# A change to a kernel

A Trainium2 kernel in raw Bass. Each change is traced through the code before it is run; then its result is given, and at the end why.

## The inputs

The reference program's inputs, by name, type and shape:

~~~text
x: float32 [4, 512, 512]
ctx_1024: float32 [4, 512, 256]
L0_attn_w_qkv: float32 [512, 1536]
L0_attn_w_o: float32 [512, 512]
L0_xattn_in_proj_w: float32 [512, 256]
L0_xattn_conv_w: float32 [512, 4]
L0_xattn_conv_b: float32 [512]
L0_xattn_x_proj_w: float32 [48, 512]
L0_xattn_dt_proj_w: float32 [512, 16]
L0_xattn_dt_proj_b: float32 [512]
L0_xattn_A_log: float32 [512, 16]
L0_xattn_D: float32 [512]
L0_ffn_w_fc: float32 [2048, 512]
L0_ffn_w_proj: float32 [512, 2048]
~~~

## The kernel

This version passes the check below. Parts that the changes do not touch are left out, as marked.

~~~python
from contextlib import ExitStack
import concourse.bass as bass
from concourse import mybir
F32 = mybir.dt.float32
F32R = mybir.dt.float32r
BF16 = mybir.dt.bfloat16
ALU = mybir.AluOpType
ACT = mybir.ActivationFunctionType
AX = mybir.AxisListType
P = 128
B, L, DM = 4, 512, 512
NH, HD = 16, 32
HALF = HD // 2
DC, DS, DR, TAPS = 256, 16, 16, 4
FF = 4 * DM
LT = L // P
ET = DM // P
KD = DM // P
KC = DC // P
FT = FF // P
EPS = 1e-5
EPS_Q = 1e-6
Q_B = 128.0
MASKED = -1e30
SLOTS = B * 8
CH = 256
# ... lines 27 to 88 stand in the diff
 'xc': [-17.4],
 'xt': [-1.6],
# ... lines 91 to 99 left out
def schedule():
    out = []
    def add(start, times, name=lambda kind, n: (kind, n)):
        for kind, at in times.items():
            out.extend((start + t, (kind, *name(kind, n))) for n, t in enumerate(at))
# ... lines 105 to 109 left out
    for s in range(SLOTS):
        start = SLOT * s
        add(start, {k: v for k, v in ATTN.items() if s or k != "stack"},
            lambda kind, n: (s, n) if kind in ("s", "e", "t") else (s,))
# ... lines 114 to 137 stand in the diff
        'dt': 0.2,
# ... lines 139 to 151 stand in the diff
        'ot': 0},
 'act': {'ln1b': 0.8,
         'inproj': 1.8,
         'xproj': 2.8,
         'ct': 3,
         'dt': 1,
# ... lines 158 to 164 stand in the diff
         'pv': 1,
         'ot': 1},
 'dve': {'s': 1,
         'ln1b': -0.8,
# ... lines 169 to 178 stand in the diff
         'proj': 5.9,
         'ln1a': -0.2,
         'ln2a': 0,
         'xa': -1,
# ... lines 183 to 197 stand in the diff
        at = {item: n for n, item in enumerate(items)}
        for kind in {item[0] for item in items}:
# ... lines 200 to 219 left out
def chunk_uses():
    holds, number, last = [], {}, {}
    for item in ORDER["pe"]:
        kind, *a = item
        if kind not in ("rot", "v", "wo"):
            continue
        key = (kind, a[0], a[1])
        if key not in number:
            number[key] = len(holds)
            holds.append(a[1] + {"rot": 0, "v": 4, "wo": 6}[kind])
        last[number[key]] = item
    return holds, number, last
# ... lines 232 to 246 stand in the diff
    return sum(x[0] == kind for x in items[:items.index(item)])
def layer_kernel(nc, t_in, out):
    sems = {}
    with ExitStack() as ctx:
        base = [(nc.sbuf_base + 31) // 32 * 32]
        def sb(name, shape, dt=F32):
            size = 4 if dt in (F32, F32R) else 2
            n = size
            for d in shape[1:]:
                n *= d
            at = base[0]
            base[0] += (n + 31) // 32 * 32
            assert base[0] <= nc.sbuf_usable_end, (name, base[0], nc.sbuf_usable_end)
            return nc.alloc_sbuf_tensor_at(name, shape, dt, offset=at)
        def sem(name):
            sems[name] = ctx.enter_context(nc.semaphore(name))
            return sems[name]
        ident = sb("ident", [P, P])
        ones = sb("ones", [P, P])
        neg_half = sb("neg_half", [P, 4])
# ... lines 267 to 277 left out
        a_neg = sb("a_neg", [P, ET, DS])
# ... lines 279 to 297 stand in the diff
        gam = sb("gam", [P, 2])
# ... lines 299 to 303 left out
        fh = sb("fh", [P, 4, 16])
# ... lines 305 to 315 left out
        late = base[0]
        base[0] = early
        raw = [sb("raw_fc", [P, 4, FF])]
        base[0] = early
# ... lines 320 to 356 stand in the diff
        const_in = {group: sem(f"const_in_{group}") for group in ("basic", "inproj", "rotary", "scan")}
# ... lines 358 to 361 left out
        bc_in = [sem(f"bc_in{i}") for i in range(BC_RING)]
# ... lines 363 to 369 stand in the diff
        da_zero = sem("da_zero")
        m_full = sem("m_full")
        m_free = {"act": sem("m_free_act"), "dve": sem("m_free_dve")}
# ... lines 373 to 379 left out
        du_ready = sem("du_ready")
# ... lines 381 to 383 left out
        da_ready = sem("da_ready")
# ... lines 385 to 392 stand in the diff
        t_full = sem("t_full")
        p_ready = sem("p_ready")
        ln2_var = sem("ln2_var")
        ln2_rstd = sem("ln2_rstd")
        ln2_ready = sem("ln2_ready")
        gate_ready = sem("gate_ready")
# ... lines 399 to 405 stand in the diff
        fx_var = sem("fx_var")
# ... lines 407 to 410 left out
        tr_free = sem("tr_free")
# ... lines 412 to 419 left out
        y_ready = sem("y_ready")
# ... lines 421 to 427 left out
        def consts(eng, *groups):
            for group in groups:
                eng.wait_ge(const_in[group], 16 * len(CONSTS[group]))
        def piece(j):
# ... lines 432 to 447 stand in the diff
                eng.wait_ge(m_free[who], count)
        def emptied(eng, n):
            who, count = FREED[n]
            eng.wait_ge(m_free[who], count)
# ... lines 452 to 456 left out
        def ring_free(r):
            if r >= 2:
                p, n = divmod(r - 2, 10)
                if n < 5:
# ... lines 461 to 470 stand in the diff
            def done(self, ins):
                ins.then_inc(self.s, 1)
                self.n += 1
# ... lines 474 to 482 left out
        def _(sp):
# ... lines 484 to 488 left out
            for item in ORDER["sp"]:
# ... lines 490 to 531 left out
                elif kind == "stack":
# ... lines 533 to 537 left out
                    for h in range(2):
# ... lines 539 to 541 left out
                        for dst, rows, src in ((q_st, (0, 64), q), (q_st, (64, 128), q), (k_st, (0, 64), k),
                                               (k_st, (64, 96), k[32:64]), (k_st, (96, 128), k[0:32])):
# ... lines 544 to 556 stand in the diff
                        sp.wait_ge(m_full, TASK["v", B - 1, 1, 1] + 1)
                        sp.wait_ge(lo_ready, 4 * B)
# ... lines 559 to 576 stand in the diff
                    sp.wait_ge(y_ready, t + 1)
                    sp.dma_start(out[t // LT, t % LT], y_out[:, t % 2, :]).then_inc(y_stored[t % 2], 16)
# ... lines 579 to 581 left out
        def _(pool):
# ... lines 583 to 590 left out
            for kind, *a in ORDER["pool"]:
                if kind == "dbu":
                    j, = a
                    b, n, h, e = piece(j)
                    i = DS * b + n
# ... lines 596 to 602 stand in the diff
                    b, et = a
                    i = ET * b + et
                    pool.wait_ge(delta_ready, i + 1)
# ... lines 606 to 612 stand in the diff
# ... lines 613 to 615 left out
# ... lines 616 to 623 stand in the diff
                    i = LT * b + t
                    pool.wait_ge(ln1_var, i + 1)
                    nc.gpsimd.tensor_tensor(rstd[:, i % 2], mv[:, i % 2, 1:2], neg_half[:, 0:1], ALU.pow)\
                        .then_inc(ln1_rstd, 1)
# ... lines 628 to 634 stand in the diff
                    pool.wait_ge(fx_var, 2 * t + n + 1)
                    nc.gpsimd.tensor_tensor(fx[:, t % 4, 2 + n:3 + n], fx[:, t % 4, 4 + n:5 + n],
                                            neg_half[:, 0:1], ALU.pow).then_inc(fx_pow, 1)
# ... lines 638 to 643 left out
        def _(act):
# ... lines 645 to 648 left out
            for kind, *a in ORDER["act"]:
                if kind == "exp":
# ... lines 651 to 654 left out
                    if j:
                        act.wait_ge(scan_done, j)
                    else:
# ... lines 658 to 664 stand in the diff
                    b, h = a
                    e = 2 * ENTRIES * b + h
                    act.wait_ge(u_ready, ET * b + 2 * h + 2)
# ... lines 668 to 672 left out
                    ins.then_inc(skip_ready, 1)
                elif kind == "ht":
                    r, tb = a
# ... lines 676 to 685 stand in the diff
                    act.wait_ge(m_full, n + 1)
                    if b and t == 0:
                        act.wait_ge(m_full, TASK["v", b - 1, 1, 1] + 1)
# ... lines 689 to 709 left out
                elif kind == "xproj":
# ... lines 711 to 716 left out
                    nc.scalar.activation(x_dbl[:], M[n % 2][0:DR + 2 * DS, :], ACT.Copy).then_inc(m_free["act"], 1)
                elif kind == "ct":
                    b, = a
# ... lines 720 to 726 stand in the diff
                    b, et = a
                    n = TASK[kind, b, et]
                    act.wait_ge(m_full, n + 1)
# ... lines 730 to 786 left out
                elif kind == "ot":
# ... lines 788 to 790 left out
                    nc.scalar.activation(o_t[:, g % 4, :], M[n % 2], ACT.Copy).then_inc(m_free["act"], 1)
                elif kind == "gate":
                    b, et = a
# ... lines 794 to 802 stand in the diff
                    if kind == "xt":
                        dst = xq_hi[:, t % 2]
# ... lines 805 to 830 stand in the diff
                        .then_inc(wsum_ready, 1)
                elif kind == "hn":
# ... lines 833 to 838 left out
        def _(pe):
# ... lines 840 to 843 left out
            for kind, *a in ORDER["pe"]:
# ... lines 845 to 942 left out
                elif kind == "pv":
# ... lines 944 to 956 left out
                    mm.then_inc(m_full, 1)
# ... lines 958 to 974 stand in the diff
# ... lines 975 to 993 left out
                elif kind == "ot":
# ... lines 995 to 998 left out
                    for i in range(LT):
                        mm = nc.tensor.transpose(M[n % 2][:, P * i:P * i + P], o_n[:, g % 2, i, :], ident[:])
# ... lines 1001 to 1020 stand in the diff
                    if kind == "xt":
                        pe.wait_ge(xq_done, t + 1)
                        src = xq[:, t % 2, :]
# ... lines 1024 to 1035 stand in the diff
                    pe.wait_ge(tr_free, TURN["xt", t] + 1)
# ... lines 1037 to 1041 left out
                    for d in range(KD):
                        for m, part in enumerate((xq_hi, xq_lo)):
                            mm = nc.tensor.matmul(UP[n % 2], part[:, t % 2, d, :], t_fc[:, d, 512 * n:512 * n + 512],
                                                  start=(d == 0 and m == 0), stop=(d == KD - 1 and m == 1))
# ... lines 1046 to 1060 stand in the diff
        def _(dve):
# ... lines 1062 to 1071 left out
            for kind, *a in ORDER["dve"]:
# ... lines 1073 to 1080 left out
                elif kind == "ht":
# ... lines 1082 to 1085 left out
# ... lines 1086 to 1098 stand in the diff
# ... lines 1099 to 1125 left out
                elif kind == "delta":
                    b, et = a
                    i = ET * b + et
                    dve.wait_ge(sp_ready, i + 1)
# ... lines 1130 to 1136 stand in the diff
                    own.settle()
# ... lines 1138 to 1174 left out
                elif kind == "on":
# ... lines 1176 to 1183 left out
                    v.tensor_tensor(o_n[:, g % 2].rearrange("p t (h c) -> p t h c", h=4),
                                    M[n % 2].rearrange("p (t h c) -> p t h c", t=LT, h=4),
                                    z.unsqueeze(3).to_broadcast([P, LT, 4, HD]), ALU.mult).then_inc(m_free["dve"], 1)
                elif kind == "wo":
                    b, c, tt = a
# ... lines 1189 to 1202 stand in the diff
                    own.settle()
                    v.tensor_scalar(ve2[:], mv2[:, :, 1], EPS, None, ALU.add).then_inc(ln2_var, 1)
# ... lines 1205 to 1227 stand in the diff
                    own.done(v.tensor_scalar(nthr[:, w:w + 1], g, EPS_Q, -0.5, ALU.add, ALU.mult))
# ... lines 1229 to 1236 stand in the diff
                    v.tensor_scalar(low[:], raw[w][:, c, :], nthr[:, w:w + 1], None, ALU.is_lt).then_inc(tern_done, 1)
# ... lines 1238 to 1257 left out
                elif kind == "xc":
# ... lines 1259 to 1262 left out
                    own.settle()
# ... lines 1264 to 1270 stand in the diff
                    own.settle()
                    scales(f, 0)
                    v.tensor_scalar(x, x, f[:, 10:11], Q_B, ALU.mult, ALU.min).then_inc(xq_done, 1)
                elif kind in ("xt", "ht_ffn"):
# ... lines 1275 to 1280 left out
                    else:
                        part = slice(4 * a[1], 4 * a[1] + 4)
# ... lines 1283 to 1290 stand in the diff
                    dve.wait_ge(gelu_done, 4 * t + n + 1)
# ... lines 1292 to 1320 left out
                elif kind == "proj":
                    t, = a
# ... lines 1323 to 1329 stand in the diff
    pos = np.arange(L, dtype=np.float32)
# ... lines 1331 to 1372 left out
    t_in = {k[3:]: nc.dram_tensor(k, v.shape, mybir.dt.from_np(v.dtype), kind="ExternalInput").ap()
            for k, v in arrays.items()}
# ... lines 1375 to 1378 left out
~~~

## The check

Each version is built for the chip and then run in the instruction-level simulator with its race detector on. The run must end, and the outputs must be finite and agree with the reference within bounds. A version can fail by a data race, a semaphore race, a deadlock, NaN or inf, wrong values, a read of memory that it has not written, or a refusal by the build. The simulator fills memory that was never written with NaN and refuses most reads of bytes that still belong to an earlier tile.

## Change 1, to the kernel above

~~~diff
--- before.py
+++ after.py
@@ -27,62 +27,67 @@
 STATES = B * DS
 ENTRIES = DS + 1
 HB_RING, BC_RING = 4, 4
-XF = 7
+XF = 8
 P_AT = [0, 512, 1024, 896]
 Q_AT = [0, 128, 384, 768]
 P_W = 1280
 STEP = 12
-SLOT = 2 * STEP
-BATCH = 8 * SLOT
-TILE_STEP = 12
-FFN_START = SLOT * SLOTS + 24
+BATCH = DS * STEP
+SLOT = 18
+AHEAD = 12
+FFN_START = 602
+TILE_STEP = 15
+TAIL_START = BATCH * B + 66
+TAIL_STEP = 12
+TAIL_LOAD = -20
 STATE = {'exp': [-3, 3], 'dbu': [-10, -5], 'scan': [0, 6], 'ht': [7.6, 8.8, 10, 11.2]}
 SKIP = {'skip': [-9, -8], 'ht': [0.4, 1.4, 2.4, 3.4]}
-ATTN = {'stack': [-15], 's': [0, 2, 4, 6, 8], 'e': [1.5, 3.5, 5.5, 7.5, 9.5], 't': [10.5, 12, 13.5, 15, 16.5], 'pv': [19]}
-QUOTIENT = {'on': [23], 'ot': [25]}
-BEFORE = [{'xload': [-187.4, -187, -184, -181.2],
+ATTN = {'stack': [-12],
+ 's': [0, 1.6, 3.2, 4.8, 6.4],
+ 'e': [1.2, 2.8, 4.4, 6, 7.6],
+ 't': [8.4, 9.6, 10.8, 12, 13.2],
+ 'pv': [15]}
+QUOTIENT = {'on': [18], 'ot': [20]}
+FRONT = [{'xload': [-187.4, -187, -184, -181.2],
   'ln1a': [-189, -188.8, -183.8, -178.2],
   'ln1b': [-186, -185.8, -180.4, -174.8],
-  'cload': [-189.4],
+  'rot': [-159.4, -151.8, -145.2, -131.4, 10, 13, 20, 23],
+  'hi': [-149.6, -130.4, 15, 25],
+  'lo': [-145.2, -129, 17, 27],
+  'v': [-126, -121.2, 27, 30],
+  'stack': [-122.4]},
+ {'xload': [-134, -130, -112, -109.5],
+  'ln1a': [-131, -127, -110, -107],
+  'ln1b': [-111.5, -109, -105, -102],
+  'rot': [-97, -93, -80, -76, -50, -46, -32, -28],
+  'hi': [-88, -71, -41, -23],
+  'lo': [-85, -68, -38, -20],
+  'v': [-14, -10, 6, 9]}]
+SSM_FRONT = [{'cload': [-189.4],
   'inproj': [-172, -165.8, -157.2, -149.2],
   'silu': [-162.4, -160, -151.4, -144.6],
   'xproj': [-138.8],
   'ct': [-136],
   'bcload': [-40, -28, -16, -4, 8, 20, 32, 44, 56, 68, 80, 92, 104, 116, 128, 140],
-  'rot': [-159.4, -151.8, -145.2, -131.4, 21.8, 24, 43, 47.2],
-  'hi': [-149.6, -130.4, 26.4, 48.2],
-  'lo': [-145.2, -129, 28.4, 50],
   'dt': [-124, -117.6, -112, -106],
   'delta': [-126, -112.2, -106, -100],
-  'du': [-118.8, -108.4, -102, -96],
-  'v': [-126, -121.2, 36, 50.6],
-  'stack': [-122.4]},
- {'xload': [-182.6, -178, -136.6, -133],
-  'ln1a': [-158, -152, -136, -132.4],
-  'ln1b': [-140, -137, -133, -131],
-  'cload': [-190],
-  'inproj': [-172, -158, -146, -134],
-  'silu': [-104, -103.6, -103.2, -102.8],
-  'xproj': [-98],
-  'ct': [-96],
+  'du': [-118.8, -108.4, -102, -96]},
+ {'cload': [-190],
+  'inproj': [-184, -174, -164, -154],
+  'silu': [-148.4, -148, -147.6, -147.2],
+  'xproj': [-144],
+  'ct': [-142],
   'bcload': [-40, -28, -16, -4, 8, 20, 32, 44, 56, 68, 80, 92, 104, 116, 128, 140],
-  'rot': [-127.6, -122, -113, -108, -48, -43, -32, -27],
-  'hi': [-118, -105, -38, -22],
-  'lo': [-115, -102, -35, -19],
-  'dt': [-92, -82, -72, -62],
-  'delta': [-90, -80, -70, -60],
-  'du': [-87, -77, -67, -57],
-  'v': [-16, -10.2, 9, 13]}]
-AFTER = {'resid': [-6],
- 'wo': [4, 6, 8, 10],
- 'ln2a': [15],
- 'ln2b': [18],
- 'gate': [23, 25.5, 28, 30.5],
+  'dt': [-114, -110, -106, -102],
+  'delta': [-112.5, -108.5, -104.5, -100.5],
+  'du': [-111, -107, -103, -99]}]
+ATTN_END = {'resid': [1.5], 'wo': [4, 6, 8, 10], 'ln2a': [15], 'ln2b': [18]}
+SSM_END = {'gate': [23, 25.5, 28, 30.5],
  'gt': [24, 26.5, 29, 31.5],
  'xadd': [36, 38, 40, 42],
  'x2store': [37.5, 39.5, 41.5, 43.5]}
-WEIGHTS = [{'fwload': [-0.2], 'wsum': [18.8, 27.8, 33, 53], 'wtot': [64.8], 'tern': [71, 89.4, 97, 109.6]},
- {'fwload': [168.5], 'wsum': [176.5, 178.5, 180.9, 181.8], 'wtot': [182.6], 'tern': [184.4, 188, 188.9, 192.1]}]
+WEIGHTS = [{'fwload': [482], 'wsum': [490, 498, 506, 514], 'wtot': [518], 'tern': [522, 536, 548, 562]},
+ {'fwload': [574], 'wsum': [586, 588, 590, 592], 'wtot': [594], 'tern': [596, 600, 604, 608]}]
 TILE = {'fxload': [-32.6],
  'xa': [-19.5],
  'xb': [-19.3],
@@ -114,24 +119,25 @@
         if s % 2:
             add(start, QUOTIENT, lambda kind, n: (s // 2,))
     for b in range(B):
-        start = BATCH * b
         args = {
             "cload": lambda n: (b,), "xproj": lambda n: (b,), "ct": lambda n: (b,), "stack": lambda n: (0,),
             "rot": lambda n: (b, n // 2, n % 2), "v": lambda n: (b, n // 2, n % 2),
             "bcload": lambda n: (DS * b + n,), "resid": lambda n: (b,), "ln2a": lambda n: (b,),
             "ln2b": lambda n: (b,), "wo": lambda n: (b, n // 2, n % 2),
         }
-        add(start, BEFORE[min(b, 1)], lambda kind, n: args.get(kind, lambda n: (b, n))(n))
-        add(start + BATCH, AFTER, lambda kind, n: args.get(kind, lambda n: (b, n))(n))
+        for start, times in ((8 * SLOT * b, FRONT[min(b, 1)]), (BATCH * b, SSM_FRONT[min(b, 1)]),
+                             (8 * SLOT * (b + 1), ATTN_END), (BATCH * (b + 1), SSM_END)):
+            add(start, times, lambda kind, n: args.get(kind, lambda n: (b, n))(n))
     for w in range(2):
-        add(SLOT * (SLOTS - 7), WEIGHTS[w], lambda kind, n: (w, n) if kind in ("wsum", "tern") else (w,))
+        add(0, WEIGHTS[w], lambda kind, n: (w, n) if kind in ("wsum", "tern") else (w,))
     for t in range(B * LT):
         times = {**TILE, **FIRST_TILE} if t == 0 else TILE
-        add(FFN_START + TILE_STEP * t, {**times, "fxload": [max(times["fxload"][0], -TILE_STEP * (t + 1))]},
-            lambda kind, n: (t, n) if kind in ("fc", "ht_ffn", "hn", "hq") else (t,))
+        start = FFN_START + TILE_STEP * t if t < AHEAD else TAIL_START + TAIL_STEP * (t - AHEAD)
+        if t >= AHEAD:
+            times = {**times, "fxload": [TAIL_LOAD]}
+        add(start, times, lambda kind, n: (t, n) if kind in ("fc", "ht_ffn", "hn", "hq") else (t,))
     return out
-LAG = {'pe': {'first': -0.05,
-        'ln1b': -0.4,
+LAG = {'pe': {'ln1b': -0.4,
         'inproj': 0,
         'xproj': 1.4,
         'ct': 2,
@@ -139,13 +145,13 @@
         'rot': 0,
         'v': -2,
         'wo': 0.4,
-        'gt': 1.4,
+        'gt': 0.5,
         's': 0,
         't': 0,
-        'xt': 3.1,
+        'xt': 0.5,
         'fc': 0.7,
         'ht_ffn': -0.9,
-        'wtot': 1.9,
+        'wtot': 0.5,
         'proj': 3.2,
         'pv': 0,
         'on': 0,
@@ -158,7 +164,7 @@
          'v': -0.2,
          't': 1,
          'ht': 0.5,
-         'xt': 1.3,
+         'xt': 1.0,
          'fc': 2.4,
          'ht_ffn': -1,
          'hn': -0.6,
@@ -169,10 +175,10 @@
          'inproj': 4.2,
          'rot': 1.6,
          'wo': 2.2,
-         'gt': 2.8,
+         'gt': 1.6,
          'ht': 0.6,
-         'wtot': 1.1,
-         'xt': 0.7,
+         'wtot': 1.2,
+         'xt': 1.6,
          'fc': 3.6,
          'ht_ffn': 0.7,
          'hn': 0.6,
@@ -183,15 +189,17 @@
          'xb': 0.4,
          'hstat': 0.1,
          'on': 1},
- 'pool': {'ln1a': -0.4, 'ln2a': 0.2, 'xa': 0.2, 'xb': 1.3, 'hstat': -3.4, 'lo': -0.8},
+ 'pool': {'ln1a': -0.4, 'ln2a': 0.2, 'xa': 0.2, 'xb': 1.3, 'hstat': 0.3, 'lo': -0.8},
  'sp': {'xproj': 6, 'lo': -1.6, 'proj': 2.5}}
+PARTS = ((0, 1, 2, 3), (2, 3, 0, 1))
 IN_PARTS = ("rot", "v", "wo")
 def order(engine):
     lag = LAG[engine]
     placed = [(t + lag.get(item[0], 0), item) for t, item in schedule()]
+    items = [item for _, item in sorted(placed, key=lambda x: x[0])]
     if engine == "pe":
-        placed += [(t + lag["first"], ("first", item)) for t, item in placed if item[0] in IN_PARTS]
-    return [item for _, item in sorted(placed, key=lambda x: x[0])]
+        items = [x for item in items for x in ((("first", item), item) if item[0] in IN_PARTS else (item,))]
+    return items
 ORDER = {engine: order(engine) for engine in LAG}
 def check_order():
     for items in ORDER.values():
@@ -232,15 +240,27 @@
 CHUNK, CHUNK_OF, LAST_USER = chunk_uses()
 LOAD_AFTER = {item: c + 2 for c, item in LAST_USER.items() if c + 2 < len(CHUNK)}
 EMPTIED_BY = {"ln1b": "act", "inproj": "act", "xproj": "act", "ct": "act", "dt": "act", "v": "act", "pv": "act",
-              "ot": "act", "on": "dve", "rot": "dve", "wo": "dve", "gt": "dve", "wtot": "dve"}
+              "ot": "act", "on": "dve", "rot": "dve", "wo": "dve"}
 TASK = {item: n for n, item in enumerate(x for x in ORDER["pe"] if x[0] in EMPTIED_BY)}
 FREED = {}
 for _who in ("act", "dve"):
     for _n, _item in enumerate(x for x in ORDER[_who] if EMPTIED_BY.get(x[0]) == _who):
         FREED[TASK[_item]] = (_who, _n + 1)
+Y_ITEMS = [x for x in ORDER["pe"] if x[0] in ("ht", "gt", "wtot")]
+Y_TURN = {item: n for n, item in enumerate(Y_ITEMS)}
+def y_reader(item):
+    return "act" if item[0] == "ht" and item[1] % ENTRIES == 0 else "dve"
+Y_FREED = {}
+for _who in ("act", "dve"):
+    for _n, _item in enumerate(x for x in ORDER[_who] if x in Y_TURN and y_reader(x) == _who):
+        Y_FREED[_item] = (_who, _n + 1)
 TURNS = [x for x in ORDER["pe"] if x[0] in ("xt", "ht_ffn")]
 assert all([x for x in ORDER[e] if x[0] in ("xt", "ht_ffn")] == TURNS for e in ("act", "dve"))
 TURN = {item: n for n, item in enumerate(TURNS)}
+TR_BANK = [n % 2 if x[1] >= AHEAD else 0 for n, x in enumerate(TURNS)]
+TR_BEFORE = [max((m for m in range(n) if TR_BANK[m] == bank), default=None) for n, bank in enumerate(TR_BANK)]
+DOWN_BANK = [t % 2 if t >= AHEAD else 0 for t in range(B * LT)]
+DOWN_BEFORE = [max((m for m in range(t) if DOWN_BANK[m] == bank), default=None) for t, bank in enumerate(DOWN_BANK)]
 SCRATCH = [x[:3] for x in ORDER["pe"] if x[0] == "dt" or (x[0] == "rot" and x[3] == 0)]
 def earlier(engine, kind, item):
     items = ORDER[engine]
@@ -279,19 +299,23 @@
         stats = sb("stats", [P, 2, 6])
         mv = sb("mv", [P, 2, 2])
         rstd = sb("rstd", [P, 2, 1])
+        w_ring_at = base[0]
         w_ring = sb("w_ring", [P, 2, KD, CH])
+        y_acc_at = base[0]
         y_acc = sb("y_acc", [P, 2, LT, DM])
         x_dbl = sb("x_dbl", [DR + 2 * DS, L])
         m_col = sb("m_col", [P, LT, 2])
+        o_t_at = base[0]
         o_t = sb("o_t", [P, ET, L])
         o_n = sb("o_n", [P, 2, LT, P])
         z_sum = sb("z_sum", [P, 2, 4, LT, 4])
+        xr_at = base[0]
         xr = sb("xr", [P, LT, DM])
         stats2 = sb("stats2", [P, LT, 6])
         mv2 = sb("mv2", [P, LT, 2])
         ve2 = sb("ve2", [P, LT])
-        rstd2 = sb("rstd2", [P, LT])
-        nmr2 = sb("nmr2", [P, LT])
+        rstd2 = sb("rstd2", [P, 2, LT])
+        nmr2 = sb("nmr2", [P, 2, LT])
         gate = sb("gate", [P, 2, L])
         ct = sb("ct", [P, 2, LT, DS])
         w_sum = sb("w_sum", [P, 2, 4])
@@ -320,37 +344,53 @@
         t_fc = sb("t_fc", [P, KD, FF], F32R)
         low = sb("low", [P, FF], BF16)
         assert base[0] <= late
+        y_out_at = base[0]
         base[0] = late
-        delta = sb("delta", [P, 2, ET, L])
-        du = sb("du", [P, 2, ET, L])
+        du_1 = sb("du_1", [P, ET, L])
+        delta_1 = sb("delta_1", [P, ET, L])
+        weights_at = base[0]
+        delta = [sb("delta_0", [P, ET, L]), delta_1]
+        du = [sb("du_0", [P, ET, L]), du_1]
         q_st = sb("q_st", [P, 2, 2, L], F32R)
         k_st = sb("k_st", [P, 2, 2, L], F32R)
-        u = sb("u", [P, ET, L])
-        hb = sb("hb", [P, HB_RING, 2, L])
+        tiles_at = base[0]
         v_sb = sb("v_sb", [P, LT, DM])
         p_t = sb("p_t", [P, 2, P_W])
         p_q = sb("p_q", [P, 2, P_W])
+        u_at = base[0]
+        u = sb("u", [P, ET, L])
+        hb = sb("hb", [P, HB_RING, 2, L])
         b_bc = sb("b_bc", [P, BC_RING, L])
-        base[0] = late
+        base[0] = weights_at
         raw.append(sb("raw_pr", [P, 4, FF]))
-        base[0] = late
+        base[0] = weights_at
         t_pr = sb("t_pr", [P, FT, DM], F32R)
+        assert base[0] <= tiles_at
+        base[0] = tiles_at
         xf = sb("xf", [P, XF, DM])
         xq = sb("xq", [P, 2, DM])
         xq_hi = sb("xq_hi", [P, 2, KD, P], F32R)
         xq_lo = sb("xq_lo", [P, 2, KD, P], F32R)
+        assert base[0] <= u_at
+        xr = [xr, xr, xr, sb("xr_last", [P, LT, DM])]
+        base[0] = y_out_at
+        y_out = sb("y_out", [P, 2, DM])
+        assert base[0] <= late
+        base[0] = w_ring_at
         h_sb = sb("h_sb", [P, 2, FF])
+        assert base[0] <= y_acc_at + 4 * LT * DM
+        base[0] = xr_at
+        hq_lo = sb("hq_lo", [P, FT, P], F32R)
+        base[0] = o_t_at
         hq_hi = sb("hq_hi", [P, FT, P], F32R)
-        hq_lo = sb("hq_lo", [P, FT, P], F32R)
-        y_out = sb("y_out", [P, 2, DM])
         ps = ctx.enter_context(nc.psum_tensor("ps", [P, 8, 512], F32))
         M = [ps[:, 0, :], ps[:, 1, :]]
         R = [ps[:, 2, :], ps[:, 3, :]]
         da = ps[:, 4:6, :]
         Y = [ps[:, 6, :], ps[:, 7, :]]
         UP = [ps[:, 2, :], ps[:, 3, :]]
-        TR = [ps[:, 4, :], ps[:, 5, :]]
-        DOWN = [ps[:, 6, :], ps[:, 7, :]]
+        TR = [ps[:, 0, :], ps[:, 4, :]]
+        DOWN = [ps[:, 1, :], ps[:, 5, :]]
         qk_d = nc.dram_tensor("qk_d", [B, 2, NH, 4, HALF, L], F32, kind="Internal").ap()
         bc_d = nc.dram_tensor("bc_d", [B, DS, L], F32, kind="Internal").ap()
         x2_d = nc.dram_tensor("x2_d", [B, LT, P, DM], F32, kind="Internal").ap()
@@ -363,7 +403,7 @@
         resid_in = sem("resid_in")
         hl_stored = sem("hl_stored")
         bc_stored = sem("bc_stored")
-        x2_stored = sem("x2_stored")
+        x2_stored = [sem(f"x2_stored{i}") for i in range(LT)]
         pool_set = sem("pool_set")
         a_exp = sem("a_exp")
         a_ready = sem("a_ready")
@@ -385,8 +425,8 @@
         dbu_ready = sem("dbu_ready")
         scan_done = sem("scan_done")
         skip_ready = sem("skip_ready")
-        ht_full = sem("ht_full")
-        ht_free = {"act": sem("ht_free_act"), "dve": sem("ht_free_dve")}
+        y_full = sem("y_full")
+        y_free = {"act": sem("y_free_act"), "dve": sem("y_free_dve")}
         s_full = sem("s_full")
         max_done = sem("max_done")
         e_done = sem("e_done")
@@ -399,7 +439,7 @@
         xadd_done = sem("xadd_done")
         act_own = sem("act_own")
         dve_own = sem("dve_own")
-        fw_in = [sem("fw_in0"), sem("fw_in1")]
+        fw_in = [[sem(f"fw_in{w}{c}") for c in range(4)] for w in range(2)]
         wsum_ready = sem("wsum_ready")
         tern_done = sem("tern_done")
         xf_in = [sem(f"xf_in{i}") for i in range(XF)]
@@ -432,16 +472,22 @@
             i, h = divmod(j, 2)
             b, n = divmod(i, DS)
             return b, n, h, 2 * (ENTRIES * b + 1 + n) + h
-        def ht_taken(eng, q):
-            r, tb = divmod(q, LT)
-            b, k = divmod(r, ENTRIES)
-            if k == 0:
-                eng.wait_ge(ht_free["act"], LT * b + tb + 1)
-            else:
-                eng.wait_ge(ht_free["dve"], LT * (DS * b + k - 1) + tb + 1)
+        def y_filled(eng, item):
+            eng.wait_ge(y_full, Y_TURN[item] + 1)
+        def y_taken(eng, item):
+            who, count = Y_FREED[item]
+            eng.wait_ge(y_free[who], count)
+        def y_bank(item):
+            return Y[Y_TURN[item] % 2]
         def hb_free(eng, e):
             if e >= HB_RING:
-                eng.wait_ge(ht_full, LT * ((e - HB_RING) // 2 + 1))
+                y_filled(eng, ("ht", (e - HB_RING) // 2, LT - 1))
+        def delta_over(eng, b):
+            eng.wait_ge(da_ready, 2 * DS * (b + 1))
+        def attention_over(eng):
+            emptied(eng, TASK["wo", B - 1, 1, 1])
+            emptied(eng, TASK["pv", SLOTS - 1])
+            emptied(eng, TASK["ot", SLOTS // 2 - 1])
         def freed(eng, n):
             if n >= 2:
                 who, count = FREED[n - 2]
@@ -461,10 +507,6 @@
                     nc.tensor.wait_ge(e_done, 5 * p + n + 1)
                 else:
                     nc.tensor.wait_ge(p_ready, 5 * p + n - 4)
-        def slots_over(eng):
-            emptied(eng, TASK["pv", SLOTS - 1])
-            eng.wait_ge(ht_full, LT * ENTRIES * B)
-            eng.wait_ge(ht_free["dve"], LT * STATES)
         class Own:
             def __init__(self, eng, s):
                 self.eng, self.s, self.n = eng, s, 0
@@ -544,13 +586,18 @@
                             sp.dma_start(dst[rows[0]:rows[1], p % 2, h, :].bitcast(F32), src).then_inc(stack_in[p % 2], 16)
                 elif kind == "resid":
                     b, = a
-                    if b:
-                        sp.wait_ge(x2_stored, 16 * LT * b)
-                    sp.dma_start(xr[:], t_in["x"][b].rearrange("t p n -> p t n")).then_inc(resid_in, 16)
+                    if b and b < B - 1:
+                        for n in range(LT):
+                            sp.wait_ge(x2_stored[n], 16 * b)
+                    if b == B - 1:
+                        sp.wait_ge(skip_ready, 2 * B)
+                        sp.wait_ge(du_ready, ET * B)
+                        sp.wait_ge(m_full, TASK["xproj", B - 1] + 1)
+                    sp.dma_start(xr[b][:], t_in["x"][b].rearrange("t p n -> p t n")).then_inc(resid_in, 16)
                 elif kind == "x2store":
                     b, t = a
                     sp.wait_ge(xadd_done, LT * b + t + 1)
-                    sp.dma_start(x2_d[b, t], xr[:, t, :]).then_inc(x2_stored, 16)
+                    sp.dma_start(x2_d[b, t], xr[b][:, t, :]).then_inc(x2_stored[t], 16)
                 elif kind == "fwload":
                     w, = a
                     if w == 0:
@@ -559,18 +606,20 @@
                         sp.wait_ge(delta_ready, ET * B)
                         sp.wait_ge(hl_stored, 64 * 4 * B)
                         sp.wait_ge(conv_done, 3 * ET * B)
-                    else:
-                        sp.wait_ge(dbu_ready, 2 * STATES)
-                        sp.wait_ge(da_ready, 2 * STATES)
-                    for c in range(4):
-                        sp.dma_start(raw[w][:, c, :], t_in[("w_fc", "w_pr")[w]][:, FF * c:FF * c + FF]).then_inc(fw_in[w], 16)
+                    for c in PARTS[w]:
+                        if w and c >= 2:
+                            sp.wait_ge(s_full, 5 * SLOTS)
+                        elif w:
+                            sp.wait_ge((da_ready, dbu_ready)[c], 2 * DS * (B - 1))
+                        sp.dma_start(raw[w][:, c, :], t_in[("w_fc", "w_pr")[w]][:, FF * c:FF * c + FF])\
+                            .then_inc(fw_in[w][c], 16)
                 elif kind == "fxload":
                     t, = a
-                    sp.wait_ge(x2_stored, 16 * LT * (t // LT + 1))
+                    sp.wait_ge(x2_stored[t % LT], 16 * (t // LT + 1))
                     if t >= XF:
                         sp.wait_ge(y_ready, t - XF + 1)
                     else:
-                        sp.wait_ge(s_full, 5 * SLOTS)
+                        sp.wait_ge(m_full, TASK["pv", SLOTS - 1] + 1)
                     sp.dma_start(xf[:, t % XF, :], x2_d[t // LT, t % LT]).then_inc(xf_in[t % XF], 16)
                 elif kind == "proj":
                     t, = a
@@ -596,7 +645,7 @@
                     pool.wait_ge(du_ready, ET * (b + 1))
                     pool.wait_ge(bc_in[i % BC_RING], 16 * (i // BC_RING + 1))
                     hb_free(pool, e)
-                    nc.gpsimd.tensor_tensor(hb[:, e % HB_RING], du[:, b % 2, 2 * h:2 * h + 2, :],
+                    nc.gpsimd.tensor_tensor(hb[:, e % HB_RING], du[b % 2][:, 2 * h:2 * h + 2, :],
                                             b_bc[:, i % BC_RING, :].unsqueeze(1).to_broadcast([P, 2, L]),
                                             ALU.mult).then_inc(dbu_ready, 1)
                 elif kind == "du":
@@ -606,7 +655,7 @@
                     pool.wait_ge(u_ready, i + 1)
                     if b >= 2:
                         pool.wait_ge(dbu_ready, 2 * DS * (b - 1))
-                    nc.gpsimd.tensor_tensor(du[:, b % 2, et, :], delta[:, b % 2, et, :], u[:, et, :], ALU.mult)\
+                    nc.gpsimd.tensor_tensor(du[b % 2][:, et, :], delta[b % 2][:, et, :], u[:, et, :], ALU.mult)\
                         .then_inc(du_ready, 1)
                 elif kind == "lo":
                     b, n = a
@@ -616,8 +665,8 @@
                 elif kind == "xadd":
                     b, t = a
                     pool.wait_ge(gate_ready, ET * (b + 1))
-                    emptied(pool, TASK["gt", b, ET - 1])
-                    nc.gpsimd.tensor_tensor(xr[:, t, :], xr[:, t, :], y_acc[:, b % 2, t, :], ALU.add)\
+                    y_taken(pool, ("gt", b, ET - 1))
+                    nc.gpsimd.tensor_tensor(xr[b][:, t, :], xr[b][:, t, :], y_acc[:, b % 2, t, :], ALU.add)\
                         .then_inc(xadd_done, 1)
                 elif kind == "ln1a":
                     b, t = a
@@ -628,7 +677,7 @@
                 elif kind == "ln2a":
                     b, = a
                     pool.wait_ge(ln2_var, b + 1)
-                    nc.gpsimd.tensor_tensor(rstd2[:], ve2[:], neg_half[:], ALU.pow).then_inc(ln2_rstd, 1)
+                    nc.gpsimd.tensor_tensor(rstd2[:, b % 2], ve2[:], neg_half[:], ALU.pow).then_inc(ln2_rstd, 1)
                 elif kind in ("xa", "xb"):
                     t, = a
                     n = (kind == "xb")
@@ -658,7 +707,7 @@
                         act.wait_ge(da_zero, 1)
                     for m in range(2):
                         et = 2 * h + m
-                        ins = nc.scalar.activation(da[:, m, 1:L], delta[:, b % 2, et, 1:L], ACT.Exp,
+                        ins = nc.scalar.activation(da[:, m, 1:L], delta[b % 2][:, et, 1:L], ACT.Exp,
                                                    scale=a_neg[:, et, n:n + 1])
                     ins.then_inc(da_ready, 1)
                 elif kind == "skip":
@@ -676,10 +725,10 @@
                     b, k = divmod(r, ENTRIES)
                     if k:
                         continue
-                    act.wait_ge(ht_full, LT * r + tb + 1)
+                    y_filled(act, (kind, r, tb))
                     if b >= 2:
                         act.wait_ge(xadd_done, LT * (b - 1))
-                    nc.scalar.activation(y_acc[:, b % 2, tb, :], Y[tb % 2], ACT.Copy).then_inc(ht_free["act"], 1)
+                    nc.scalar.activation(y_acc[:, b % 2, tb, :], y_bank((kind, r, tb)), ACT.Copy).then_inc(y_free["act"], 1)
                 elif kind == "ln1b":
                     b, t = a
                     n = TASK[kind, b, t]
@@ -720,7 +769,7 @@
                     n = TASK[kind, b]
                     act.wait_ge(m_full, n + 1)
                     if b >= 2:
-                        act.wait_ge(ht_free["dve"], LT * DS * (b - 1))
+                        y_taken(act, ("ht", ENTRIES * (b - 1) - 1, LT - 1))
                     nc.scalar.activation(ct[:, b % 2], M[n % 2][:, 0:LT * DS].rearrange("p (t n) -> p t n", t=LT),
                                          ACT.Copy).then_inc(m_free["act"], 1)
                 elif kind == "dt":
@@ -794,9 +843,9 @@
                     i = ET * b + et
                     act.wait_ge(ln2_ready, b + 1)
                     if i >= 2:
-                        act.wait_ge(m_full, TASK["gt", (i - 2) // ET, (i - 2) % ET] + 1)
-                    nc.scalar.activation(gate[:, i % 2, :], xr[:, et, :], ACT.Silu, bias=nmr2[:, et:et + 1],
-                                         scale=rstd2[:, et:et + 1]).then_inc(gate_ready, 1)
+                        y_filled(act, ("gt", (i - 2) // ET, (i - 2) % ET))
+                    nc.scalar.activation(gate[:, i % 2, :], xr[b][:, et, :], ACT.Silu, bias=nmr2[:, b % 2, et:et + 1],
+                                         scale=rstd2[:, b % 2, et:et + 1]).then_inc(gate_ready, 1)
                 elif kind in ("xt", "ht_ffn"):
                     t = a[0]
                     tr = TURN[(kind, *a)]
@@ -805,26 +854,30 @@
                         if t >= 2:
                             act.wait_ge(fc_full, 4 * (t - 1))
                         else:
-                            slots_over(act)
+                            attention_over(act)
                     else:
                         dst = hq_hi[:, 4 * a[1]:4 * a[1] + 4]
                         if t:
                             act.wait_ge(proj_full, t)
                     act.wait_ge(tr_full, tr + 1)
-                    nc.scalar.activation(dst, TR[tr % 2].rearrange("p (k n) -> p k n", n=P), ACT.Copy)\
+                    nc.scalar.activation(dst, TR[TR_BANK[tr]].rearrange("p (k n) -> p k n", n=P), ACT.Copy)\
                         .then_inc(tr_hi, 1)
                 elif kind == "fc":
                     t, n = a
                     act.wait_ge(fc_full, 4 * t + n + 1)
                     if t >= 2:
                         act.wait_ge(tr_full, TURN["ht_ffn", t - 2, 3] + 1)
+                    elif t == 1:
+                        act.wait_ge(xadd_done, LT * (B - 1))
                     nc.scalar.activation(h_sb[:, t % 2, 512 * n:512 * n + 512], UP[n % 2], ACT.Gelu,
                                          scale=fx[:, t % 4, 12:13]).then_inc(gelu_done, 1)
                 elif kind == "wsum":
-                    w, c = a
-                    act.wait_ge(fw_in[w], 64)
-                    if w or c:
-                        act.wait_ge(wsum_ready, 4 * w + c)
+                    w, n = a
+                    c = PARTS[w][n]
+                    act.wait_ge(fw_in[w][c], 16)
+                    i = 4 * w + n
+                    if i:
+                        act.wait_ge(wsum_ready, i)
                     if w:
                         act.wait_ge(tern_done, 8)
                     nc.scalar.activation(low[:], raw[w][:, c, :], ACT.Abs, accum_out=w_sum[:, w, c:c + 1])\
@@ -958,17 +1011,17 @@
                 elif kind == "ht":
                     r, tb = a
                     b, k = divmod(r, ENTRIES)
-                    q = LT * r + tb
+                    q = Y_TURN[kind, r, tb]
                     if k:
                         pe.wait_ge(scan_done, 2 * (DS * b + k))
                     else:
                         pe.wait_ge(skip_ready, 2 * b + 2)
                     if q >= 2:
-                        ht_taken(pe, q - 2)
+                        y_taken(pe, Y_ITEMS[q - 2])
                     for et in range(ET):
                         mm = nc.tensor.transpose(Y[q % 2][:, P * et:P * et + P],
                                                  hb[:, (2 * r + et // 2) % HB_RING, et % 2, P * tb:P * tb + P], ident[:])
-                    mm.then_inc(ht_full, 1)
+                    mm.then_inc(y_full, 1)
                 elif kind == "wo":
                     b, c, tt = a
                     wc, n = CHUNK_OF[kind, b, c], TASK[(kind, *a)]
@@ -1001,20 +1054,20 @@
                     mm.then_inc(m_full, 1)
                 elif kind == "gt":
                     b, et = a
-                    n = TASK[kind, b, et]
+                    q = Y_TURN[kind, b, et]
                     pe.wait_ge(gate_ready, ET * b + et + 1)
-                    freed(pe, n)
+                    y_taken(pe, Y_ITEMS[q - 2])
                     for lt in range(LT):
-                        mm = nc.tensor.transpose(M[n % 2][:, P * lt:P * lt + P],
+                        mm = nc.tensor.transpose(Y[q % 2][:, P * lt:P * lt + P],
                                                  gate[:, (ET * b + et) % 2, P * lt:P * lt + P], ident[:])
-                    mm.then_inc(m_full, 1)
+                    mm.then_inc(y_full, 1)
                 elif kind == "wtot":
                     w, = a
-                    n = TASK[kind, w]
+                    q = Y_TURN[kind, w]
                     pe.wait_ge(wsum_ready, 4 * (w + 1))
-                    freed(pe, n)
-                    nc.tensor.matmul(M[n % 2][:, 0:4], ones[:], w_sum[:, w, :], start=True, stop=True)\
-                        .then_inc(m_full, 1)
+                    y_taken(pe, Y_ITEMS[q - 2])
+                    nc.tensor.matmul(Y[q % 2][:, 0:4], ones[:], w_sum[:, w, :], start=True, stop=True)\
+                        .then_inc(y_full, 1)
                 elif kind in ("xt", "ht_ffn"):
                     t = a[0]
                     tr = TURN[(kind, *a)]
@@ -1024,12 +1077,14 @@
                     else:
                         pe.wait_ge(hq_done, 2 * t + a[1] // 2 + 1)
                         src = h_sb[:, t % 2, 512 * a[1]:512 * a[1] + 512]
-                    if tr >= 2:
-                        pe.wait_ge(tr_free, tr - 1)
+                    if TR_BEFORE[tr] is not None:
+                        pe.wait_ge(tr_free, TR_BEFORE[tr] + 1)
+                    elif TR_BANK[tr] == 0:
+                        attention_over(pe)
                     else:
                         pe.wait_ge(scan_done, 2 * STATES)
                     for d in range(4):
-                        mm = nc.tensor.transpose(TR[tr % 2][:, P * d:P * d + P], src[:, P * d:P * d + P], ident[:])
+                        mm = nc.tensor.transpose(TR[TR_BANK[tr]][:, P * d:P * d + P], src[:, P * d:P * d + P], ident[:])
                     mm.then_inc(tr_full, 1)
                 elif kind == "fc":
                     t, n = a
@@ -1046,15 +1101,17 @@
                     mm.then_inc(fc_full, 1)
                 elif kind == "proj":
                     t, = a
-                    if t >= 2:
-                        pe.wait_ge(y_ready, t - 1)
+                    if DOWN_BEFORE[t] is not None:
+                        pe.wait_ge(y_ready, DOWN_BEFORE[t] + 1)
+                    elif DOWN_BANK[t] == 0:
+                        attention_over(pe)
                     else:
-                        pe.wait_ge(ht_free["dve"], LT * STATES)
+                        pe.wait_ge(scan_done, 2 * STATES)
                     pe.wait_ge(tern_done, 16)
                     pe.wait_ge(tr_free, TURN["ht_ffn", t, 3] + 1)
                     for k in range(FT):
                         for m, part in enumerate((hq_hi, hq_lo)):
-                            mm = nc.tensor.matmul(DOWN[t % 2], part[:, k, :], t_pr[:, k, :],
+                            mm = nc.tensor.matmul(DOWN[DOWN_BANK[t]], part[:, k, :], t_pr[:, k, :],
                                                   start=(k == 0 and m == 0), stop=(k == FT - 1 and m == 1))
                     mm.then_inc(proj_full, 1)
         @block.vector
@@ -1086,13 +1143,11 @@
                     n = k - 1
                     if n == 0:
                         emptied(dve, TASK["ct", b])
-                        dve.wait_ge(ht_free["act"], LT * b + tb + 1)
-                    else:
-                        dve.wait_ge(ht_free["dve"], LT * (DS * b + n - 1) + tb + 1)
-                    dve.wait_ge(ht_full, LT * r + tb + 1)
+                    y_taken(dve, (kind, r - 1, tb))
+                    y_filled(dve, (kind, r, tb))
                     y = y_acc[:, b % 2, tb, :]
-                    v.scalar_tensor_tensor(out=y, in0=Y[tb % 2], scalar=ct[:, b % 2, tb, n:n + 1], in1=y,
-                                           op0=ALU.mult, op1=ALU.add).then_inc(ht_free["dve"], 1)
+                    v.scalar_tensor_tensor(out=y, in0=y_bank((kind, r, tb)), scalar=ct[:, b % 2, tb, n:n + 1], in1=y,
+                                           op0=ALU.mult, op1=ALU.add).then_inc(y_free["dve"], 1)
                 elif kind == "ln1a":
                     b, t = a
                     i = LT * b + t
@@ -1130,7 +1185,7 @@
                     if b >= 2:
                         dve.wait_ge(da_ready, 2 * DS * (b - 1))
                         dve.wait_ge(du_ready, ET * (b - 2) + et + 1)
-                    d = delta[:, b % 2, et, :]
+                    d = delta[b % 2][:, et, :]
                     own.done(v.tensor_scalar(d, tmp[:, 1, :], 1.0, 1.0, ALU.add, ALU.subtract))
                     own.settle()
                     own.done(v.tensor_tensor(d, tmp[:, 1, :], d, ALU.subtract))
@@ -1189,14 +1244,14 @@
                     n = TASK[(kind, *a)]
                     dve.wait_ge(resid_in, 16 * (b + 1))
                     dve.wait_ge(m_full, n + 1)
-                    dst = xr[:, 2 * tt:2 * tt + 2, CH * c:CH * c + CH]
+                    dst = xr[b][:, 2 * tt:2 * tt + 2, CH * c:CH * c + CH]
                     v.tensor_tensor(dst, M[n % 2].rearrange("p (t n) -> p t n", t=2), dst, ALU.add)\
                         .then_inc(m_free["dve"], 1)
                 elif kind == "ln2a":
                     b, = a
                     emptied(dve, TASK["wo", b, 1, 1])
                     for t in range(LT):
-                        own.done(v.bn_stats(stats2[:, t], xr[:, t, :]))
+                        own.done(v.bn_stats(stats2[:, t], xr[b][:, t, :]))
                     own.settle()
                     for t in range(LT):
                         own.done(v.bn_aggr(mv2[:, t], stats2[:, t]))
@@ -1205,23 +1260,21 @@
                 elif kind == "ln2b":
                     b, = a
                     dve.wait_ge(ln2_rstd, b + 1)
-                    v.scalar_tensor_tensor(out=nmr2[:], in0=mv2[:, :, 0], scalar=-1.0, in1=rstd2[:],
+                    v.scalar_tensor_tensor(out=nmr2[:, b % 2], in0=mv2[:, :, 0], scalar=-1.0, in1=rstd2[:, b % 2],
                                            op0=ALU.mult, op1=ALU.mult).then_inc(ln2_ready, 1)
                 elif kind == "gt":
                     b, et = a
-                    n = TASK[kind, b, et]
-                    dve.wait_ge(ht_free["dve"], LT * DS * (b + 1))
-                    dve.wait_ge(m_full, n + 1)
+                    y_taken(dve, ("ht", ENTRIES * (b + 1) - 1, LT - 1))
+                    y_filled(dve, (kind, b, et))
                     dst = y_acc[:, b % 2, :, P * et:P * et + P]
-                    v.tensor_tensor(dst, M[n % 2].rearrange("p (t n) -> p t n", t=LT), dst, ALU.mult)\
-                        .then_inc(m_free["dve"], 1)
+                    v.tensor_tensor(dst, y_bank((kind, b, et)).rearrange("p (t n) -> p t n", t=LT), dst, ALU.mult)\
+                        .then_inc(y_free["dve"], 1)
                 elif kind == "wtot":
                     w, = a
-                    n = TASK[kind, w]
                     g = gam[:, w:w + 1]
-                    dve.wait_ge(m_full, n + 1)
-                    v.tensor_reduce(g, M[n % 2][:, 0:4], AX.X, ALU.add).then_inc(m_free["dve"], 1)
-                    emptied(dve, n)
+                    y_filled(dve, (kind, w))
+                    v.tensor_reduce(g, y_bank((kind, w))[:, 0:4], AX.X, ALU.add).then_inc(y_free["dve"], 1)
+                    y_taken(dve, (kind, w))
                     own.done(v.tensor_scalar(g, g, 1.0 / (DM * FF), None, ALU.mult))
                     own.settle()
                     own.done(v.tensor_scalar(thr[:, w:w + 1], g, EPS_Q, 0.5, ALU.add, ALU.mult))
@@ -1229,8 +1282,8 @@
                     own.done(v.tensor_scalar(gam_q[:, w:w + 1], g, 1.0 / Q_B, None, ALU.mult))
                     own.settle()
                 elif kind == "tern":
-                    w, c = a
-                    n = 4 * w + c
+                    w, n = a
+                    c, n = PARTS[w][n], 4 * w + n
                     dst = (t_fc[:, c, :], t_pr[:, 4 * c:4 * c + 4, :].rearrange("p a n -> p (a n)"))[w]
                     if n:
                         dve.wait_ge(tern_done, 2 * n)
@@ -1264,7 +1317,7 @@
                     if t >= 2:
                         dve.wait_ge(tr_full, TURN["xt", t - 2] + 1)
                     else:
-                        slots_over(dve)
+                        attention_over(dve)
                     own.done(v.tensor_scalar(x, xf[:, t % XF, :], f[:, 0:1], f[:, 7:8], ALU.subtract, ALU.mult))
                     own.settle()
                     own.done(v.tensor_reduce(f[:, 8:9], x, AX.X, ALU.max, apply_absolute_value=True))
@@ -1283,8 +1336,11 @@
                         hi, dst = hq_hi[:, part], hq_lo[:, part]
                         if t:
                             dve.wait_ge(proj_full, t)
+                        else:
+                            for n in range(LT):
+                                dve.wait_ge(x2_stored[n], 16 * (B - 1))
                     dve.wait_ge(tr_hi, tr + 1)
-                    v.scalar_tensor_tensor(out=dst, in0=TR[tr % 2].rearrange("p (k n) -> p k n", n=P), scalar=-Q_B,
+                    v.scalar_tensor_tensor(out=dst, in0=TR[TR_BANK[tr]].rearrange("p (k n) -> p k n", n=P), scalar=-Q_B,
                                            in1=hi.bitcast(F32), op0=ALU.max, op1=ALU.subtract).then_inc(tr_free, 1)
                 elif kind == "fc":
                     t, n = a
@@ -1323,7 +1379,7 @@
                     dve.wait_ge(proj_full, t + 1)
                     if t >= 2:
                         dve.wait_ge(y_stored[t % 2], 16 * (t // 2))
-                    v.scalar_tensor_tensor(out=y_out[:, t % 2, :], in0=DOWN[t % 2], scalar=fh[:, t % 4, 12:13],
+                    v.scalar_tensor_tensor(out=y_out[:, t % 2, :], in0=DOWN[DOWN_BANK[t]], scalar=fh[:, t % 4, 12:13],
                                            in1=xf[:, t % XF, :], op0=ALU.mult, op1=ALU.add).then_inc(y_ready, 1)
 def constants():
     import numpy as np
~~~

### Trace

1. Diff order.
 - Constants: XF 7 to 8, SLOT 24 to 18, BATCH stays 192, FFN_START 602, AHEAD 12, tail start 834.
 - Schedule split: attention front at 144b, scan front at 192b. Weight loads at 482 and 574.
 - LAG edited; PE `first` now directly precedes its item.
 - `gt` and `wtot` leave the M ring for the Y ring (banks 6, 7), with `y_full` and `y_free`.
 - TR moves to banks 0 and 4, DOWN to 1 and 5, selected by AHEAD.
 - SBUF: `rstd2`/`nmr2` doubled; `delta`/`du` become lists; `xr_last`, `y_out`, `h_sb`, `hq_lo`, `hq_hi`, raw_pr and t_pr get new overlays.
 - `x2_stored` split in four, `fw_in` per part. `slots_over` becomes `attention_over`.

2. Weight overlay. From `weights_at`: delta_0 8192, du_0 8192, q_st 8192, k_st 8192, total 32768. raw_pr is 4*2048*4 = 32768 and t_pr 16*512*4 = 32768, so the assert holds with equality. Part c=0 lies on delta_0, 1 on du_0, 2 on q_st, 3 on k_st. PARTS[1] loads 2, 3 first after `s_full` 160. Part 0 waits `da_ready` 96 and part 1 `dbu_ready` 96, which end batches 0..2; batch 3 uses delta_1 and du_1. Could Pool's `du` of batch 2 still read delta_0? Exp j=95 waits `scan_done` 95, whose scans need dbu, which waits `du_ready` 12. Ordered.

3. Tile overlay. xf 16384 + xq 4096 + xq_hi 4096 + xq_lo 4096 = 28672; v_sb 8192 + p_t 10240 + p_q 10240 = 28672. xf slots 0..3 are v_sb, closed by `m_full` of pv(31). Slots 4..7 fall in p_t. Might a DVE reader of p_t be left? On SP, fxload(4) at 629.4 follows x2store(2,*) at 613.5 to 619.5, which waits `xadd_done`, behind DVE gt(2), and that is queued after DVE on(15) at 577. xq and its halves wait `attention_over`.

4. `xr_last` starts at u_at and spans 8192, exactly u. Readers of u visible are skip, du and xproj; resid(3) waits `skip_ready` 8, `du_ready` 16 and `m_full` of xproj(3). The last silu precedes these. Resid(1) and resid(2) wait all four `x2_stored` at 16b.

5. h_sb is 16384: half 0 covers w_ring (8192), half 1 covers y_acc[0]. Tile 0 comes after attention, hence after the last wo. Tile 1 carries `act.wait_ge(xadd_done, LT * (B - 1))` = 12, so batch 2 has finished with y_acc[0]; batch 3 uses y_acc[1], beyond h_sb. hq_hi covers o_t exactly, after the last wo. hq_lo covers the old xr; DVE waits each `x2_stored[n]` at 48 at t=0. y_out's earlier owners are in left-out lines, but an assert keeps it below `late`, and FFN work follows fwload(0)'s waits.

6. Can x2_stored be met by mixed increments now that batch 3 has its own buffer? x2store(2,n) and x2store(3,n) share semaphore n. On SP, fxload(8..11) at 689.4 to 734.4 wait 48 before x2store(3,n) at 805.5 and later. Resid separates batches 0, 1 and 2. fxload(12) at 814 follows x2store(3,3) at 811.5. Each value has one meaning.

7. rstd2/nmr2 by b%2: ln2 of batch 3 (591) overlaps gate of batch 2 (599), different halves. Batch 2 over batch 0: its wo needs resid(2), which waits stores of batch 1. Batch 3 over 1: SP queued x2store(1) (421.5 to 427.5) before resid(3), so its `xadd_done` wait of 8 stands between. ve2 is rewritten after DVE's own ln2b, which waited `ln2_rstd`.

8. Y ring. PE fills bank q%2 after `y_taken(Y_ITEMS[q-2])`; readers use the same index. Would DVE visit items in another order and block? PE around 192(b+1): ht 23.2, gt 24.5, 27, 29.5, ht 31.6, gt 32, ht 32.8. DVE: 23.8, 25.6, 28.1, 30.6, 32.2, 33.1, 33.4. The same order. wtot(0): PE 518.5 between ht 515.2 and 523.6, DVE 519.2. wtot(1): PE 594.5 before ht 595.6; DVE 595.2 before 596.2. `y_reader` gives Act exactly the k=0 items, which match its `continue`. DVE ht waits the previous entry's release, whichever engine did it.

9. M banks handed over: the last M tasks are wo(3,*) at 580.4 to 586.4, freed by DVE in order. PE's first bank 0 TR use and DOWN use wait `attention_over`; the first uses of banks 4 and 5 wait `scan_done` 128. Later uses wait TR_BEFORE or DOWN_BEFORE plus one, and `tr_free` follows Act through `tr_hi`. R as UP is safe after emptied pv(31); fc's own first wait is left out, but `tr_free` of xt orders it.
 M-ring order: release minus fill lags range from 0.8 to 1.8 on Act and 1 to 1.8 on DVE, so a swap needs tasks within about 1 unit, and a block needs a swap at distance two. None appears in the places examined; not all were enumerated.

10. New cross-engine waits for cycles. SP at fxload(0) near 569 waits pv(31) at 573; stack(31) was issued at 546 and bcloads through 560, enough for states 48 to 50. fwload(1) waits on work placed before 574. DVE ht_ffn(0) waits x2store(2), needing gt(2,3) at DVE 609.1 and Pool xadd at 618. Act fc(1) comes after gate(2,3) at 606.5. Tile offsets for ht_ffn are left out, but it must follow fc of tile 0. No cycle found.

11. inproj(1) at 8 precedes ln1b(1) at 32.5. Is that a deadlock? The former order also had inproj at -172 before ln1b at -140 and ran, so inproj does not consume that batch's ln1b. ln1b(b) waits `m_full` of v(b-1), after every rot of that batch in PE order.

12. wsum and tern: c from PARTS, tuple right side uses the old n; wtot follows all four sums; wsum(1) waits `tern_done` 8 before reusing `low`. Parts have own semaphores, one DMA each. Operands stay legal: transposes fp32 to PSUM, Pool touches SBUF only.

13. Weighing. No fault followed to its end. The riskiest new access is Act's h_sb write at tile 1 over y_acc[0], closed by `act.wait_ge(xadd_done, LT * (B - 1))`. Residual risk is a deadlock from the rearranged orders or a left-out buffer under y_out. The forecast is a pass.

Verdict before the run: it passes the check (chance of passing: 76 in 100).

### Result

The version passed the check.

## Why change 1 passed

A near version read memory that it had not written, or went out of bounds:

~~~text
RuntimeError: Attempt to read data for sbuf tensor hq_lo_118 (id: 75) accessed memory that's potentially conflicting with
  - h_sb_117 (line 280, 
~~~

From that version to this one:

~~~diff
--- before.py
+++ after.py
@@ -310,4 +310,5 @@
         o_n = sb("o_n", [P, 2, LT, P])
         z_sum = sb("z_sum", [P, 2, 4, LT, 4])
+        xr_at = base[0]
         xr = sb("xr", [P, LT, DM])
         stats2 = sb("stats2", [P, LT, 6])
@@ -378,5 +379,6 @@
         base[0] = w_ring_at
         h_sb = sb("h_sb", [P, 2, FF])
-        base[0] = y_acc_at
+        assert base[0] <= y_acc_at + 4 * LT * DM
+        base[0] = xr_at
         hq_lo = sb("hq_lo", [P, FT, P], F32R)
         base[0] = o_t_at
@@ -866,4 +868,6 @@
                     if t >= 2:
                         act.wait_ge(tr_full, TURN["ht_ffn", t - 2, 3] + 1)
+                    elif t == 1:
+                        act.wait_ge(xadd_done, LT * (B - 1))
                     nc.scalar.activation(h_sb[:, t % 2, 512 * n:512 * n + 512], UP[n % 2], ACT.Gelu,
                                          scale=fx[:, t % 4, 12:13]).then_inc(gelu_done, 1)
@@ -1334,5 +1338,6 @@
                             dve.wait_ge(proj_full, t)
                         else:
-                            dve.wait_ge(xadd_done, LT * (B - 1))
+                            for n in range(LT):
+                                dve.wait_ge(x2_stored[n], 16 * (B - 1))
                     dve.wait_ge(tr_hi, tr + 1)
                     v.scalar_tensor_tensor(out=dst, in0=TR[TR_BANK[tr]].rearrange("p (k n) -> p k n", n=P), scalar=-Q_B,
~~~

The tightest place is the new stack of buffers under `h_sb`. It is 2*2048*4 = 16384 bytes from `w_ring_at`; `w_ring` is 8192, so half 1 covers exactly `y_acc[0]`.

The near version set `base[0] = y_acc_at` for `hq_lo`, 16*128*4 = 8192 bytes, so `hq_lo` and half 1 of `h_sb` were the same bytes. Both are live at once: tile 1's GELU output goes there while `proj` of tile 0 still needs `hq_lo`. The message names exactly `hq_lo` and `h_sb`.

This version sets `base[0] = xr_at`, and the 8192 bytes of `hq_lo` fill the old `xr`; the assert on `h_sb` holds with equality. The waits moved with the buffers. Half 1 is first written under `act.wait_ge(xadd_done, LT * (B - 1))`, 12, when batch 2 has finished with `y_acc[0]` and batch 3 uses `y_acc[1]`. `hq_lo` is first written after each `x2_stored[n]` reaches 48, when the stores of batch 2 out of `xr` have landed; batch 3 has `xr_last`.

The deciding rule, that two live tiles may not share bytes, shows in the message; the sizes come from the code. The near layout on a chip, and this layout without the two waits, are not run.

The trace in hindsight. The forecast was right. Step 5 decided it: it placed `h_sb` half 1 on `y_acc[0]` and `hq_lo` on the old `xr`, and named both waits, 12 and 48. It did not say in words that `hq_lo` must stay clear of `h_sb`, though its placements show it. The result settles, for the simulator, the doubts about the M-ring order in step 9, wait cycles in step 10 and `inproj` before `ln1b` in step 11. Steps 4 (last silu), 5 (owners under `y_out`), 9 (`fc`'s first wait) and 10 (`ht_ffn` offsets) leaned on left-out lines, and step 11 on the passing order.

To carry over. When late-phase buffers are laid over early ones, compute each byte range and check it against the other late buffers as well as the old owners. When a buffer moves, see that each range's first new writer waits for that range's last old reader, DMA stores included.
